# A change to a kernel

A Trainium2 kernel in raw Bass. Each change is traced through the code before it is run; then its result is given, and at the end why.

## The inputs

From the reference program:

~~~python
kernel_name = 'mk_decoder_postln_d1_seqx_r4_18b121'
~~~

The reference program's inputs, by name, type and shape:

~~~text
x: float32 [8, 112, 256]
ctx_1024: float32 [8, 375, 256]
mask_Bx1x1xS2_ff0: float32 [8, 1, 1, 375]
L0_attn_W1: float32 [256, 256]
L0_attn_b1: float32 [256]
L0_attn_W2: float32 [256, 256]
L0_attn_b2: float32 [256]
L0_attn_W3: float32 [256, 256]
L0_attn_b3: float32 [256]
L0_attn_W4: float32 [256, 256]
L0_attn_b4: float32 [256]
L0_xattn_cq_w: float32 [256, 256]
L0_xattn_cq_b: float32 [256]
L0_xattn_ck_w: float32 [256, 256]
L0_xattn_ck_b: float32 [256]
L0_xattn_cv_w: float32 [256, 256]
L0_xattn_cv_b: float32 [256]
L0_xattn_co_w: float32 [256, 256]
L0_xattn_co_b: float32 [256]
L0_xattn_co_g: float32 [256]
L0_xattn_co_be: float32 [256]
L0_xattn_sq_w: float32 [256, 256]
L0_xattn_sq_b: float32 [256]
L0_xattn_sk_w: float32 [256, 256]
L0_xattn_sk_b: float32 [256]
L0_xattn_sv_w: float32 [256, 256]
L0_xattn_sv_b: float32 [256]
L0_xattn_so_w: float32 [256, 256]
L0_xattn_so_b: float32 [256]
L0_xattn_so_g: float32 [256]
L0_xattn_so_be: float32 [256]
L0_xattn_fi_w: float32 [256, 1024]
L0_xattn_fi_b: float32 [1024]
L0_xattn_fo_w: float32 [1024, 256]
L0_xattn_fo_b: float32 [256]
L0_xattn_fo_g: float32 [256]
L0_xattn_fo_be: float32 [256]
L0_ffn_centroids: float32 [8, 256]
L0_ffn_gamma: float32 [8, 256]
L0_ffn_beta: float32 [8, 256]
L0_ffn_W1: float32 [8, 1024, 256]
L0_ffn_b1: float32 [8, 1024]
L0_ffn_W2: float32 [8, 256, 1024]
L0_ffn_b2: float32 [8, 256]
~~~

## The kernel

This version passes the check below. Parts that the changes do not touch are left out, as marked.

~~~python
import numpy as np
import concourse.bass as bass
from concourse import mybir
from contextlib import ExitStack, nullcontext
F32 = mybir.dt.float32
I32 = mybir.dt.int32
U32 = mybir.dt.uint32
ALU = mybir.AluOpType
ACT = mybir.ActivationFunctionType
AX = mybir.AxisListType
B, S, D, KX = 8, 112, 256, 375
H, HD = 16, 16
F, E = 1024, 8
C = D // 128
FC = F // 128
FEED = [((0, 1), 34.09), ((2, 3), 39.15), ((4, 5), 45.43), ((6,), 49.62), ((7,), 52.39)]
FN = max(len(batches) for batches, _ in FEED) * S
KP, KC = 125, 3
HG = 4
NG = H // HG
GROUPS = B * NG
HB = 128 // HD
VW = D + HD
EXTRA = (B * S - 1) // 128
TILES = E + EXTRA
XW = D + 4
ALPHA, TOKEN, MEAN, RSTD = range(D, XW)
NR = 6
RS, RP, RO = 4, 2, 2
EPS = 1e-5
FAR = 4096.0
ROUNDS = FC // RS
COLS = dict(b1=0, b2=2, b3=4, cqb=6, ckb=8, cvb=10, sqb=12, skb=14, svb=16, fib=18, cog=26, cobe=28,
            sog=30, sobe=32, gamma=34, beta=50, moeb1=66, cent=130)
NCOLS = 146
ROWS = ["b4", "cob", "cog", "cobe", "sob", "sog", "sobe", "fob", "fog", "fobe"]
WEIGHTS = ["W1", "W2", "W3", "W4", "cq", "ck", "cv", "co", "sq", "sk", "sv", "so"]
FIRST_START = (0.04, 0.04, 2, 2.72, 7.08, 8.99, 14.85, 18.96)
FIRST = {"aqk": -9.03, "av": -7.45, "as": -7.93, "at": -6.87, "apv": -5.86, "ay": -4.85, "ab": -3.9, "ax": -2.83}
CONTEXT_START = (-1.96, 4.6, 8.05, 13.28, 15.83, 20.93, 23.52, 28.12)
CONTEXT = {"ck": (-1.7, -1.7), "cv": (-1.7, -1.7, -1.7)}
CROSS = {"cq": (-1.54,), "cob": (6.16,), "cot": (6.59,), "cy": (8.39,), "cb": (9.26,),
         "cx": (10.77,)}
CROSS_GROUP = {"ct": (1.0, 1.0, 1.03), "cpv": (2.02,)}
SCORES = -0.3
HEADS = (-0.18, -0.04, 0.0, 0.0)
SELF_START = (11.0, 15.0, 19.0, 23.0, 27.0, 31.0, 35.0, 38.95)
SELF_PACE = (1.0, 1.11, 1.0, 1.0, 1.0, 1.0, 1.0, 0.94)
SELF = {"sqk": (0.28,), "sv": (3.48,), "sob": (8.36,), "sot": (9.79,), "sy": (10.8,),
        "sb": (11.46,), "sx": (12.47,)}
SELF_GROUP = {"ss": 2.01, "st": 3.08, "spv": 4.02}
FEED_STAGES = {"f1": 0.48, "f2": 1.7, "zf": 2.59, "zb": 3.99, "zn": 4.65, "zx": 4.74, "sc": 5.75, "rk": 6.76}
SEND = (40.92, 41.81, 45.97, 47.66, 55.71, 55.45, 56.62, 58.26)
def steps():
    due = []
    for u in range(B):
        due += [(FIRST_START[u] + lag, stage, u) for stage, lag in FIRST.items()]
        due += [(CONTEXT_START[u] + lag, stage, len(lags) * u + n) for stage, lags in CONTEXT.items() for n, lag in enumerate(lags)]
        due += [(NG * u + lag, stage, len(lags) * u + n) for stage, lags in CROSS.items() for n, lag in enumerate(lags)]
        due += [(SELF_START[u] + lag - (lag > NG and NG * (1 - SELF_PACE[u])), stage, len(lags) * u + n)
                for stage, lags in SELF.items() for n, lag in enumerate(lags)]
        due += [(SELF_START[u] + g * SELF_PACE[u] + lag, stage, u * NG + g) for stage, lag in SELF_GROUP.items() for g in range(NG)]
    for n in range(GROUPS):
        due.append((n + SCORES, "cs", n))
        due += [(n + lag, "cm", n * HG + j) for j, lag in enumerate(HEADS)]
        due += [(n + lag, stage, len(lags) * n + k) for stage, lags in CROSS_GROUP.items() for k, lag in enumerate(lags)]
    for q, (batches, start) in enumerate(FEED):
        due += [(start + FEED_STAGES["f1"], "f1", q * ROUNDS + h) for h in range(ROUNDS)]
        due += [(start + j + lag, stage, u) for j, u in enumerate(batches) for stage, lag in FEED_STAGES.items() if stage != "f1"]
    due += [(start, "al", u) for u, start in enumerate(SEND)]
    return [(stage, i) for _, stage, i in sorted(due, key=lambda d: d[0])]
STEPS = steps()
def number(increments):
    count, before = 0, {}
    for stage in STEPS:
        if stage[0] in increments:
            before[stage] = count
            count += increments[stage[0]]
    return before, count
OUT, N_OUT = number(dict(aqk=2, av=1, apv=1, ay=1, ax=1, ck=1, cv=1, cq=1, cpv=1, cob=1, cot=1, cy=1, cx=1,
                         sqk=2, sv=1, spv=1, sob=1, sot=1, sy=1, sx=1, f2=1, zx=1, sc=1, rk=1))
PT, _ = number({"as": 1, "at": 1, "ct": 1, "st": 1})
COPIED, _ = number({"at": 1, "ct": 1, "st": 1})
ROUND, _ = number({"cs": 1, "ss": 1, "f1": 1})
SCORED, _ = number({"cs": 1, "ss": 1, "f1": RS})
OPENED, N_NORM = number(dict(ay=1, cy=1, sy=1, f2=1, zf=1))
FINISHED, _ = number(dict(ab=1, cb=1, sb=1, zf=1, zb=1))
FINISHES = dict(ay="ab", cy="cb", sy="sb", f2="zf", zf="zb")
PROBS, _ = number({"as": 1, "cm": 1, "ss": HG})
NEGMAX, _ = number({"as": 1, "ss": 1})
NORMED, _ = number({"at": 1})
RESID, _ = number(dict(ab=1, cb=1, sb=1))
HIDDEN, _ = number({"f1": RS})
KEPT, _ = number({"cq": 1})
def decoder_layer(nc, xT, xrow, ctxT, mask, weights, fi, fo, cols, rows, b2rows, moe, x_slots, x_more, out):
    ctx = ExitStack()
    with ctx:
        def sb(name, shape, dt=F32):
            return ctx.enter_context(nc.sbuf_tensor(name, shape, dt))
        def sem(name):
            return ctx.enter_context(nc.semaphore(name))
        MOE_WORDS = E * 2 * C * F
        ARENA = 48834
        arena = sb("arena", [128, ARENA])
        top = [0]
        def take(words):
            top[0] += words
            assert top[0] <= ARENA, top
            return arena[:, top[0] - words:top[0]]
        def ring(words, shape, n=2):
            names, sizes = shape
            return take(n * words).rearrange(f"p (r {' '.join(names)}) -> p r {' '.join(names)}", r=n, **dict(zip(names, sizes)))
# ... lines 113 to 115 left out
        QTa, KTa, OTa = ring(C * S, rows_T), ring(C * S, rows_T), ring(C * S, rows_T)
        va = take(4 * D).rearrange("p (u v) -> p u v", u=4)
# ... lines 118 to 122 left out
        OTc = ring(C * S, rows_T, 1)
        keysT = take(2 * C * KX).rearrange("p (r c k) -> p r c k", r=2, c=C)
        context = take(2 * C * KX).rearrange("p (r c k) -> p r c k", r=2, c=C)
        values = take(2 * KC * VW).rearrange("p (r k v) -> p r k v", r=2, k=KC)
        masks = take(2 * KX).rearrange("p (r k) -> p r k", r=2)
        qzC = take(2 * C * 2 * S).rearrange("p (r c h s) -> p r c h s", r=2, c=C, h=2)
        probsC = take(2 * HG * KX).rearrange("p (r k) -> p r k", r=2 * HG)
        probsTC = take(2 * KC * HG * S).rearrange("p (r k n) -> p r k n", r=2, k=KC)
        headsTC = take(2 * NG * S).rearrange("p (r g s) -> p r g s", r=2, g=NG)
        headsC = take(D)
        cross_end = top[0]
        wS = take(4 * C * D).rearrange("p (w c n) -> p w c n", w=4, c=C)
        x2T = ring(C * S, rows_T)
        KTs, OTs = ring(C * S, rows_T), ring(C * S, rows_T, 1)
        vrows = take(2 * VW).rearrange("p (u v) -> p u v", u=2)
        qzS = take(2 * C * 2 * S).rearrange("p (r c h s) -> p r c h s", r=2, c=C, h=2)
        probsS = take(2 * HG * S).rearrange("p (r k) -> p r k", r=2 * HG)
        probsTS = take(2 * HG * S).rearrange("p (r k n) -> p r k n", r=2, k=1)
        headsTS = take(2 * NG * S).rearrange("p (r g s) -> p r g s", r=2, g=NG)
        headsS = take(D)
        take(max(0, MOE_WORDS - top[0]))
        self_end = top[0]
        fi_sb = take(C * F).rearrange("p (c f) -> p c f", c=C)
# ... lines 146 to 153 left out
        R = {name: spread[0:S, i] for i, name in enumerate(ROWS)}
        W = {name: (wA, wC, wS)[i // 4][:, i % 4] for i, name in enumerate(WEIGHTS)}
# ... lines 156 to 159 left out
        def take_late(words):
            late[0] += words
            assert late[0] <= ARENA
            return arena[:, late[0] - words:late[0]]
# ... lines 164 to 174 left out
        ident = sb("ident", [128, 128])
# ... lines 176 to 178 left out
        sums = {k: sb("sums" + k, [128, B, h]) for k, h in (("a", 1), ("c", H), ("s", H))}
        recips = {k: sb("recips" + k, [128, B, h]) for k, h in (("a", 1), ("c", H), ("s", H))}
# ... lines 181 to 215 left out
        scores = ctx.enter_context(nc.psum_tensor("bank_scores", [128, RS * 512], F32))
        score_bank = [scores[:, b * 512:(b + 1) * 512] for b in range(RS)]
        pt_bank = [ctx.enter_context(nc.psum_tensor(f"bank_pt{i}", [128, 512], F32)) for i in range(RP)]
        out_bank = [ctx.enter_context(nc.psum_tensor(f"bank_out{i}", [128, 512], F32)) for i in range(RO)]
        bank = [*score_bank, *pt_bank, *out_bank]
        def col(name, i=0, p=128):
            return consts[0:p, COLS[name] + i:COLS[name] + i + 1]
        w_first, w_second, w_third, w_cross, w_self, w_ffn = [sem(n) for n in "w_first w_second w_third w_cross w_self w_ffn".split()]
        consts_in, b4_in, rows_in, x_first_in, x_early_in, x_late_in, xrow_in, zero_in, moe_b2_in = [sem(n) for n in (
            "consts_in", "b4_in", "rows_in", "x_first_in", "x_early_in", "x_late_in", "xrow_in", "zero_in", "moe_b2_in")]
        ctx_in, mask_in = (sem("ctx_in0"), sem("ctx_in1")), (sem("mask_in0"), sem("mask_in1"))
        setup, setup_dve, pool_setup, biases_added = sem("setup"), sem("setup_dve"), sem("pool_setup"), sem("biases_added")
        (out_full, out_free, score_full, pt_full, pt_free, scores_masked, negmax_ready, probs_ready, probs_normed,
         stats_ready, vareps_ready, rstd_ready, norm_done, resid_ready, x1_biased, hidden_ready,
         dve_chain, pool_chain) = [sem(n) for n in (
            "out_full out_free score_full pt_full pt_free scores_masked negmax_ready probs_ready probs_normed "
            "stats_ready vareps_ready rstd_ready norm_done resid_ready x1_biased hidden_ready "
            "dve_chain pool_chain").split()]
        (e_chain, x5_stats, x5_vareps, x5_rstd, best_ready, exped, alphaed, picked, placed, scattered, totals, more_placed,
# ... lines 235 to 244 left out
        def pt_read(n):
            stage = stage_of_pt[n]
            return (probs_ready, PROBS[stage] + 1) if stage[0] == "as" else (pt_free, COPIED[stage] + 1)
        stage_of_round = {ROUND[stage]: stage for stage in ROUND}
        def bank_read(n, b):
            stage = stage_of_round[n]
            if stage[0] == "cs":
                return scores_masked, stage[1] * HG + b + 1
            if stage[0] == "ss":
                return probs_ready, PROBS[stage] + b + 1
            return hidden_ready, HIDDEN[stage] + b + 1
        def all_probs(kind, n):
            return PROBS["cm", n * HG + HG - 1] + 1 if kind == "c" else PROBS["ss", n] + HG
        def group(n):
            u, g = divmod(n, NG)
            return u, g, g // 2, g % 2
        def further_tiles(engine, experts=True):
            engine.wait_ge(more_placed, 3)
            loaded = [engine.value_load(tile_expert[0:1, c:c + 1], min_val=0, max_val=E - 1)
                      for c in (*range(EXTRA if experts else 0), EXTRA)]
            return loaded[-1], loaded[:-1]
        def when_used(engine, used, j):
            return engine.If(used > j - E) if j >= E else nullcontext()
# ... lines 268 to 314 left out
        def _(pe):
            mm = nc.tensor.matmul
            def out_slot(n):
                if n >= RO:
                    pe.wait_ge(out_free, n - RO + 1)
                return out_bank[n % RO]
            def score_slot(n, b):
                if n:
                    pe.wait_ge(*bank_read(n - 1, b))
                return score_bank[b]
            def pt_slot(n):
                if n >= RP:
                    pe.wait_ge(*pt_read(n - RP))
                return pt_bank[n % RP]
            def project_T(slot, w, src):
                dst = out_slot(slot)
                for m in range(C):
                    for k in range(C):
                        last = mm(dst[:, m * S:(m + 1) * S], w[:, k, m * 128:(m + 1) * 128], src[:, k], start=k == 0, stop=k == C - 1)
                last.then_inc(out_full, 1)
            def project_keys(slot, m, src):
                dst = out_slot(slot)
                for k in range(C):
                    last = mm(dst[:, 0:KX], W["ck"][:, k, m * 128:(m + 1) * 128], src[:, k], start=k == 0, stop=k == C - 1)
                last.then_inc(out_full, 1)
            def project_rows(slot, src, w, rows=S):
                dst = out_slot(slot)
                for k in range(C):
                    last = mm(dst[0:rows, 0:D], src[:, k], w[:, k], start=k == 0, stop=k == C - 1)
                last.then_inc(out_full, 1)
            def transposed_rows(slot, src):
                dst = out_slot(slot)
                for m in range(C):
                    last = nc.tensor.transpose(dst[:, m * S:(m + 1) * S], src[:, m * 128:(m + 1) * 128], ident[0:S, 0:S])
                last.then_inc(out_full, 1)
            pe.wait_ge(setup, 1)
            for stage, i in STEPS:
# ... lines 352 to 364 left out
                elif stage == "as":
                    pe.wait_ge(out_free, OUT["aqk", i] + 2)
                    dst = pt_slot(PT[stage, i])
                    for k in range(C):
                        last = mm(dst[0:S, 0:S], QTa[:, i % 2, k], KTa[:, i % 2, k], start=k == 0, stop=k == C - 1)
                    last.then_inc(pt_full, 1)
                elif stage == "at":
                    dst = pt_slot(PT[stage, i])
                    pe.wait_ge(probs_normed, NORMED[stage, i] + 1)
                    nc.tensor.transpose(dst[0:S, 0:S], probsA[0:S, i % 2], ident[0:S, 0:S]).then_inc(pt_full, 1)
                elif stage == "apv":
                    dst = out_slot(slot)
                    pe.wait_ge(pt_free, COPIED["at", i] + 1)
                    pe.wait_ge(out_free, OUT["av", i] + 1)
                    for m in range(C):
                        last = mm(dst[:, m * S:(m + 1) * S], va[0:S, i % 4, m * 128:(m + 1) * 128], probsTA[0:S, i % 2],
                                  start=True, stop=True)
                    last.then_inc(out_full, 1)
                elif stage in ("ay", "cy", "sy"):
                    of, src = {"a": ("apv", OTa), "c": ("cot", OTc), "s": ("sot", OTs)}[kind]
                    pe.wait_ge(out_free, OUT[of, i] + 1)
                    project_rows(slot, src[:, i % 2 if kind == "a" else 0], W[{"a": "W4", "c": "co", "s": "so"}[kind]])
                elif stage in ("ax", "cx", "sx", "zx"):
                    opened = {"a": "ay", "c": "cy", "s": "sy", "z": "zf"}[kind]
# ... lines 389 to 411 left out
                elif stage == "cs":
# ... lines 413 to 416 left out
                    for j in range(HG):
                        at = slice(32 * j, 32 * j + 32)
                        last = mm(score_bank[j][0:S, 0:KX], qzC[at, u % 2, m, p], keysT[at, u % 2, m], start=True, stop=True)
                    last.then_inc(score_full, 1)
                elif stage == "ss":
                    u, g, m, p = group(i)
                    pe.wait_ge(out_free, OUT["sqk", u] + 2)
                    score_slot(ROUND[stage, i], HG - 1)
                    for j in range(HG):
                        at = slice(32 * j, 32 * j + 32)
                        last = mm(score_bank[j][0:S, 0:S], qzS[at, u % 2, m, p], KTs[at, u % 2, m], start=True, stop=True)
                    last.then_inc(score_full, 1)
                elif stage in ("ct", "st"):
                    kc, kp, probs = (KC, KP, probsC) if kind == "c" else (1, S, probsS)
                    n, c = divmod(i, kc)
                    dst = pt_slot(PT[stage, i])
                    if c == 0:
                        pe.wait_ge(probs_ready, all_probs(kind, n))
                    for j in range(HG):
                        last = nc.tensor.transpose(dst[0:kp, j * S:(j + 1) * S],
                                                   probs[0:S, (n % 2) * HG + j, c * kp:(c + 1) * kp], ident[0:S, 0:S])
                    last.then_inc(pt_full, 1)
                elif stage in ("cpv", "spv"):
                    u, g = divmod(i, NG)
                    kc, kp, probsT = (KC, KP, probsTC) if kind == "c" else (1, S, probsTS)
                    dst = out_slot(slot)
                    pe.wait_ge(pt_free, COPIED[kind + "t", kc * i + kc - 1] + 1)
                    pe.wait_ge(out_free, OUT["cv", KC * u + KC - 1] + 1 if kind == "c" else OUT["sv", u] + 1)
                    for c in range(kc):
                        for j in range(HG):
                            v = values[0:kp, u % 2, c] if kind == "c" else vrows[0:kp, u % 2]
                            at = (g * HG + j) * HD
                            last = mm(dst[32 * j:32 * j + 32, 0:S], v[:, at:at + 32], probsT[0:kp, i % 2, c, j * S:(j + 1) * S],
                                      start=c == 0, stop=c == kc - 1)
                    last.then_inc(out_full, 1)
                elif stage in ("cob", "sob"):
                    pe.wait_ge(out_free, OUT[kind + "pv", NG * i + NG - 1] + 1)
                    dst = out_slot(slot)
                    headsT = headsTC if kind == "c" else headsTS
                    for g in range(NG):
                        last = nc.tensor.transpose(dst[0:S, g * 128:(g + 1) * 128], headsT[:, i % 2, g], ident[:, :])
                    last.then_inc(out_full, 1)
                elif stage in ("cot", "sot"):
                    pe.wait_ge(out_free, OUT[kind + "ob", i] + 1)
                    transposed_rows(slot, (headsC if kind == "c" else headsS)[0:S])
                elif stage == "f1":
                    q, h = divmod(i, ROUNDS)
                    batches = FEED[q][0]
                    if h == 0:
                        if q == 0:
                            pe.wait_ge(w_ffn, 32)
                        pe.wait_ge(out_free, OUT["sx", batches[-1]] + 1)
                    n = len(batches) * S
                    for b in range(RS):
# ... lines 471 to 546 left out
        def _(dve):
            v = nc.vector
            chain = [0]
            def link(ins):
                chain[0] += 1
                ins.then_inc(dve_chain, 1)
            def linked():
                dve.wait_ge(dve_chain, chain[0])
            dve.wait_ge(setup, 1)
            v.reduce_sum(qhead[:, :], ident[:, :].rearrange("p (h d) -> p h d", d=HD), axis=AX.X).then_inc(setup_dve, 1)
            dve.wait_ge(setup_dve, 1)
            v.reduce_sum(qmask[:, :], qhead[:, :].rearrange("p (r h) -> p h r", h=2), axis=AX.X).then_inc(setup_dve, 1)
            dve.wait_ge(setup_dve, 2)
            v.tensor_scalar(qmask[:, :], qmask[:, :], 1.0 / HD ** 0.5, None, ALU.mult).then_inc(setup_dve, 1)
            dve.wait_ge(setup_dve, 3)
            dve.wait_ge(setup, 6)
            dve.wait_ge(consts_in, 16)
            def full(n):
                dve.wait_ge(out_full, n + 1)
                return out_bank[n % RO]
            def open_norm(stage, i):
                k = OPENED[stage, i]
                if k >= NR:
                    was, wi = next(s for s, n in OPENED.items() if n == k - NR)
                    dve.wait_ge(norm_done, FINISHED[FINISHES[was], wi] + 1)
                    if was in ("cy", "sy"):
                        dve.wait_ge(out_full, OUT[was[0] + "x", wi] + 1)
                        dve.wait_ge(resid_ready, B + RESID[was[0] + "b", wi] + 1)
                return k
            def take_stats(k):
                v.bn_stats(stats[0:S, k % NR], ybuf[0:S, k % NR]).then_inc(dve_chain, 1)
                chain[0] += 1
                linked()
                v.bn_aggr(meanvar[0:S, k % NR], stats[0:S, k % NR]).then_inc(stats_ready, 1)
            for stage, i in STEPS:
# ... lines 582 to 606 left out
                        last.then_inc(out_free, 1)
                elif stage in ("av", "sv"):
                    src = full(slot)
                    dst = va[0:S, i % 4] if kind == "a" else vrows[0:S, i % 2, 0:D]
                    v.tensor_copy(dst, src[0:S, 0:D]).then_inc(out_free, 1)
                elif stage == "as":
                    n = PT[stage, i]
                    dve.wait_ge(pt_full, n + 1)
                    v.tensor_reduce(negmax["a"][0:S, i], pt_bank[n % RP][0:S, 0:S], AX.X, ALU.max, negate=True)\
                        .then_inc(negmax_ready, 1)
                elif stage == "at":
                    dve.wait_ge(probs_ready, PROBS["as", i] + 1)
                    link(v.reciprocal(recips["a"][0:S, i], sums["a"][0:S, i]))
                    linked()
                    v.tensor_scalar(probsA[0:S, i % 2], probsA[0:S, i % 2], recips["a"][0:S, i], None, ALU.mult)\
                        .then_inc(probs_normed, 1)
                elif stage in ("apv", "cot", "sot"):
                    src = full(slot)
                    dst, bias = {"a": (OTa, "b3"), "c": (OTc, "cvb"), "s": (OTs, "svb")}[kind]
                    r = i % 2 if kind == "a" else 0
                    v.tensor_scalar(dst[:, r, 0], src[:, 0:S], col(bias, 0), None, ALU.add)
                    v.tensor_scalar(dst[:, r, 1], src[:, S:2 * S], col(bias, 1), None, ALU.add).then_inc(out_free, 1)
                elif stage in ("ay", "cy", "sy", "f2"):
                    k = open_norm(stage, i)
                    src = full(slot)
                    made = {"ay": lambda: i, "cy": lambda: B + RESID["ab", i], "sy": lambda: B + RESID["cb", i],
                            "f2": lambda: B + RESID["sb", i]}[stage]()
                    dve.wait_ge(resid_ready, made + 1)
                    v.tensor_tensor(ybuf[0:S, k % NR], src[0:S, 0:D], resid[0:S, i], ALU.add).then_inc(out_free, 1)
                    dve.wait_ge(out_free, slot + 1)
                    take_stats(k)
# ... lines 638 to 654 left out
                elif stage == "ck":
                    u, m = divmod(i, C)
                    v.tensor_scalar(keysT[:, u % 2, m], full(slot)[:, 0:KX], col("ckb", m), None, ALU.add).then_inc(out_free, 1)
                elif stage == "cv":
                    u, c = divmod(i, KC)
                    v.tensor_copy(values[0:KP, u % 2, c, 0:D], full(slot)[0:KP, 0:D]).then_inc(out_free, 1)
                elif stage == "cm":
                    n, j = divmod(i, HG)
                    u, g, m, p = group(n)
# ... lines 664 to 666 left out
                    if j == 0 and n >= 2:
                        dve.wait_ge(pt_full, PT["ct", KC * (n - 1) - 1] + 1)
                    dve.wait_ge(score_full, SCORED["cs", n] + 1)
                    v.tensor_tensor_reduce(out=probsC[0:S, i % (2 * HG)], in0=score_bank[j][0:S, 0:KX], in1=masks[0:S, u % 2],
                                           scale=-1.0, scalar=3.0e38, op0=ALU.add, op1=ALU.min,
                                           accum_out=negmax["c"][0:S, u, at:at + 1]).then_inc(scores_masked, 1)
                elif stage == "ss":
                    u, g, m, p = group(i)
                    dve.wait_ge(score_full, SCORED[stage, i] + 1)
                    v.tensor_reduce(negmax["s"][0:S, u, g * HG:(g + 1) * HG],
                                    scores[0:S].rearrange("p (j s) -> p j s", j=HG)[:, :, 0:S], AX.X, ALU.max,
                                    negate=True).then_inc(negmax_ready, 1)
                elif stage in ("cpv", "spv"):
                    u, g = divmod(i, NG)
                    src = full(slot)
                    v.tensor_copy((headsTC if kind == "c" else headsTS)[:, u % 2, g], src[:, 0:S]).then_inc(out_free, 1)
                elif stage in ("cob", "sob"):
                    src = full(slot)
                    dve.wait_ge(probs_ready, all_probs(kind, NG * i + NG - 1))
                    link(v.reciprocal(recips[kind][0:S, i], sums[kind][0:S, i]))
                    linked()
                    v.tensor_tensor((headsC if kind == "c" else headsS)[0:S].rearrange("p (h d) -> p h d", d=HD),
                                    src[0:S, :].rearrange("p (h d) -> p h d", d=2 * HD)[:, :, 0:HD],
                                    recips[kind][0:S, i].unsqueeze(2).to_broadcast([S, H, HD]), ALU.mult).then_inc(out_free, 1)
                elif stage == "zf":
                    kf = OPENED["f2", i]
                    dve.wait_ge(rstd_ready, kf + 1)
# ... lines 694 to 696 left out
                    linked()
                    dve.wait_ge(x1_biased, KEPT["cq", i] + 1)
                    v.scalar_tensor_tensor(ybuf[0:S, k % NR], ybuf[0:S, kf % NR], rstd[0:S, kf % NR], x1[0:S, i],
                                           ALU.mult, ALU.add).then_inc(norm_done, 1)
                    dve.wait_ge(norm_done, FINISHED[stage, i] + 1)
                    take_stats(k)
# ... lines 703 to 746 left out
                def elink(ins):
                    ec[0] += 1
                    ins.then_inc(e_chain, 1)
                    dve.wait_ge(e_chain, ec[0])
# ... lines 751 to 772 left out
            def normalise_tile(j):
                dve.wait_ge(tile_in[j % 4], 16 * (j // 4 + 1))
                x = xs[:, j % 4]
                if j >= 2:
                    dve.wait_ge(t_xT_full, j - 1)
                v.tensor_scalar(xsn[:, j % 2], x[:, 0:D], x[:, MEAN:MEAN + 1], x[:, RSTD:RSTD + 1], ALU.subtract, ALU.mult)\
                    .then_inc(t_normed, 1)
                v.tensor_copy(tile_token[:, j:j + 1], x[:, TOKEN:TOKEN + 1])
# ... lines 781 to 809 left out
            def finish_tile(j):
                dve.wait_ge(t_rstd, j + 1)
                if j >= 2:
                    dve.wait_ge(y_sent[j % 2], 16 * (j // 2))
                v.tensor_scalar(ys[:, j % 2], yrow[:, j % 2], meanvar[:, j % NR, 0:1], rstd[:, j % NR], ALU.subtract, ALU.mult)\
                    .then_inc(t_y_ready, 1)
# ... lines 816 to 828 left out
        def _(act):
# ... lines 830 to 839 left out
            for stage, i in STEPS:
# ... lines 841 to 852 left out
                elif stage == "cm":
                    u, at = divmod(i, H)
                    act.wait_ge(scores_masked, i + 1)
                    a.activation(probsC[0:S, i % (2 * HG)], probsC[0:S, i % (2 * HG)], ACT.Exp, bias=negmax["c"][0:S, u, at:at + 1],
                                 scale=-1.0, accum_out=sums["c"][0:S, u, at:at + 1]).then_inc(probs_ready, 1)
                elif stage == "ss":
                    u, g, m, h = group(i)
                    if i >= 2:
                        act.wait_ge(pt_full, PT["st", i - 2] + 1)
                    act.wait_ge(negmax_ready, NEGMAX[stage, i] + 1)
                    for j in range(HG):
                        at = g * HG + j
                        a.activation(probsS[0:S, (i % 2) * HG + j], score_bank[j][0:S, 0:S], ACT.Exp,
                                     bias=negmax["s"][0:S, u, at:at + 1], accum_out=sums["s"][0:S, u, at:at + 1])\
                            .then_inc(probs_ready, 1)
                elif stage in ("ct", "st"):
                    kc, kp, probsT = (KC, KP, probsTC) if kind == "c" else (1, S, probsTS)
                    n, c = divmod(i, kc)
                    if n >= 2 and c == 0:
                        act.wait_ge(out_full, OUT[kind + "pv", n - 2] + 1)
                    act.wait_ge(pt_full, PT[stage, i] + 1)
                    a.activation(probsT[0:kp, n % 2, c], pt_bank[PT[stage, i] % RP][0:kp, 0:HG * S], ACT.Copy).then_inc(pt_free, 1)
                elif stage == "f1":
                    q, h = divmod(i, ROUNDS)
                    if h == 0 and q == 0:
                        act.wait_ge(zero_in, 16 * TILES)
                    elif h == 0 and q >= 2:
                        act.wait_ge(out_full, OUT["f2", FEED[q - 2][0][-1]] + 1)
                    n = len(FEED[q][0]) * S
                    for b in range(RS):
                        f = h * RS + b
                        act.wait_ge(score_full, SCORED[stage, i] + b + 1)
                        a.activation(hiddenT[:, q % 2, f, 0:n], score_bank[b][:, 0:n], ACT.Gelu, bias=col("fib", f))\
                            .then_inc(hidden_ready, 1)
# ... lines 887 to 890 left out
            for j in range(TILES):
# ... lines 892 to 894 left out
                with when_used(act, used, j):
                    if j >= 2:
                        act.wait_ge(t_y_full, j - 1)
                    for half in range(2):
                        act.wait_ge(t_hid_full, 2 * j + half + 1)
                        for f in range(4):
                            b = consts[:, bass.ds(expert[j] * FC + COLS["moeb1"] + half * 4 + f, 1)]
# ... lines 902 to 905 left out
        def _(pool):
            g = nc.gpsimd
            g.memset(ident[:, :], 0.0).then_inc(pool_setup, 1)
            pool.wait_ge(pool_setup, 1)
            g.affine_select(out=ident[:, :], in_=ident[:, :], compare_op=ALU.not_equal, fill=1.0, base=0, pattern=[[-1, 128]],
                            channel_multiplier=1).then_inc(setup, 1)
            g.memset(values[:, 0, :, D:], 0.0).then_inc(setup, 1)
            g.memset(values[:, 1, :, D:], 0.0).then_inc(setup, 1)
            g.memset(vrows[:, :, D:], 0.0).then_inc(setup, 1)
            g.memset(scal[:, 0:1], EPS).then_inc(setup, 1)
            g.memset(scal[:, 1:2], -0.5).then_inc(setup, 1)
            g.memset(zero, 0.0).then_inc(setup, 1)
            g.memset(scal[:, 2:3], EPS / 4).then_inc(setup, 1)
            g.memset(lower[:, :], 1.0).then_inc(pool_setup, 1)
            g.memset(ones[:, :], 1.0).then_inc(setup, 1)
            pool.wait_ge(pool_setup, 2)
            g.affine_select(out=lower[:, :], in_=lower[:, :], compare_op=ALU.is_gt, fill=0.0, base=0, pattern=[[1, S]],
                            channel_multiplier=-1).then_inc(setup, 1)
            g.iota(rev[:, :], pattern=[[-1, E]], base=E, channel_multiplier=0,
                   allow_small_or_imprecise_dtypes=True).then_inc(setup, 1)
            g.iota(thr[:, :, :], pattern=[[0, E], [128, EXTRA]], base=128, channel_multiplier=0,
                   allow_small_or_imprecise_dtypes=True).then_inc(setup, 1)
            g.iota(tidx[:, :, :], pattern=[[1, EXTRA], [0, E - 1]], base=0, channel_multiplier=0,
                   allow_small_or_imprecise_dtypes=True).then_inc(setup, 1)
# ... lines 930 to 939 left out
            def inverse_deviation(k, rows, stats_sem, ready_sem, n, eps=0):
                pool.wait_ge(stats_sem, n + 1)
                g.tensor_tensor(vareps[0:rows, k % NR], meanvar[0:rows, k % NR, 1:2], scal[0:rows, eps:eps + 1], ALU.add).then_inc(vareps_ready, 1)
                vareps_count[0] += 1
                pool.wait_ge(vareps_ready, vareps_count[0])
                g.tensor_tensor(rstd[0:rows, k % NR], vareps[0:rows, k % NR], scal[0:rows, 1:2], ALU.pow).then_inc(ready_sem, 1)
            pool.wait_ge(xrow_in, 16)
            pool.wait_ge(b4_in, 16)
            for u in range(B):
                g.tensor_tensor(resid[0:S, u], resid[0:S, u], R["b4"], ALU.add).then_inc(resid_ready, 1)
            pool.wait_ge(rows_in, 16)
            g.tensor_tensor(R["cobe"], R["cobe"], R["sob"], ALU.add).then_inc(biases_added, 1)
            g.tensor_tensor(R["sobe"], R["sobe"], R["fob"], ALU.add).then_inc(biases_added, 1)
            pool.wait_ge(biases_added, 2)
            chain = 0
            for stage, i in STEPS:
                if stage in FINISHES:
                    inverse_deviation(OPENED[stage, i], S, stats_ready, rstd_ready, OPENED[stage, i])
                elif stage == "ab":
                    pool.wait_ge(norm_done, FINISHED[stage, i] + 1)
                    g.tensor_tensor(resid[0:S, i], x1[0:S, i], R["cob"], ALU.add).then_inc(resid_ready, 1)
                elif stage == "cq":
                    pool.wait_ge(out_full, OUT["ax", i] + 1)
                    pool.wait_ge(resid_ready, B + RESID["ab", i] + 1)
                    g.tensor_tensor(x1[0:S, i], x1[0:S, i], R["fobe"], ALU.add).then_inc(x1_biased, 1)
                elif stage == "zn":
                    pool.wait_ge(x5_stats, i + 1)
                    g.tensor_tensor(xrows[0:S, i, RSTD:RSTD + 1], xrows[0:S, i, RSTD:RSTD + 1], scal[0:S, 0:1], ALU.add)\
                        .then_inc(x5_vareps, 1)
                    pool.wait_ge(x5_vareps, i + 1)
                    g.tensor_tensor(xrows[0:S, i, RSTD:RSTD + 1], xrows[0:S, i, RSTD:RSTD + 1], scal[0:S, 1:2], ALU.pow)\
                        .then_inc(x5_rstd, 1)
# ... lines 972 to 1004 left out
            for j in range(E - 2, TILES):
                with when_used(pool, used, j):
                    pool.wait_ge(y_sent[j % 2], 16 * (j // 2 + 1))
def kernel(**inputs):
    import concourse.bacc as bacc
    from concourse.bass_utils import run_bass_kernel_spmd
    a = {n: np.ascontiguousarray(v) for n, v in inputs.items()}
    at, xa, mo = "L0_attn_", "L0_xattn_", "L0_ffn_"
    def chunks(w):
        return w.reshape(-1, 128, w.shape[-1]).transpose(1, 0, 2)
    def columns(v):
        return v.reshape(-1, 128).T
    x = a["x"]
    quads = np.arange(D).reshape(C, 2, HG, HD).transpose(0, 2, 1, 3).reshape(-1)
    for n in ("cq", "ck", "sq", "sk"):
        a[xa + n + "_w"], a[xa + n + "_b"] = a[xa + n + "_w"][:, quads], a[xa + n + "_b"][quads]
    w = [a[at + n] for n in ("W1", "W2", "W3", "W4")]
    w += [a[xa + n + "_w"] for n in ("cq", "ck", "cv", "co", "sq", "sk", "sv", "so")]
    cols = [a[at + n] for n in ("b1", "b2", "b3")]
# ... lines 1024 to 1044 left out
    ap = {n: nc.dram_tensor(n, v.shape, mybir.dt.from_np(v.dtype), kind="ExternalInput").ap() for n, v in arrays.items()}
    x_slots = nc.dram_tensor("x_slots", ((E + B) * 128, XW), F32, kind="Internal").ap()
    x_more = nc.dram_tensor("x_more", ((EXTRA + B) * 128, XW), F32, kind="Internal").ap()
    out = nc.dram_tensor("out", (B * S + 256, D), F32, kind="ExternalOutput").ap()
# ... lines 1049 to 1052 left out
~~~

## The check

Each version is built for the chip and then run in the instruction-level simulator with its race detector on. The run must end, and the outputs must be finite and agree with the reference within bounds. A version can fail by a data race, a semaphore race, a deadlock, NaN or inf, wrong values, a read of memory that it has not written, or a refusal by the build. The simulator fills memory that was never written with NaN and refuses most reads of bytes that still belong to an earlier tile.

## Change 1, to the kernel above

~~~diff
--- before.py
+++ after.py
@@ -20,7 +20,7 @@
 NG = H // HG
 GROUPS = B * NG
 HB = 128 // HD
-VW = D + HD
+VW = 3 * D // 2
 EXTRA = (B * S - 1) // 128
 TILES = E + EXTRA
 XW = D + 4
@@ -29,6 +29,7 @@
 RS, RP, RO = 4, 2, 2
 EPS = 1e-5
 FAR = 4096.0
+RT = 4
 ROUNDS = FC // RS
 COLS = dict(b1=0, b2=2, b3=4, cqb=6, ckb=8, cvb=10, sqb=12, skb=14, svb=16, fib=18, cog=26, cobe=28,
             sog=30, sobe=32, gamma=34, beta=50, moeb1=66, cent=130)
@@ -39,16 +40,18 @@
 FIRST = {"aqk": -9.03, "av": -7.45, "as": -7.93, "at": -6.87, "apv": -5.86, "ay": -4.85, "ab": -3.9, "ax": -2.83}
 CONTEXT_START = (-1.96, 4.6, 8.05, 13.28, 15.83, 20.93, 23.52, 28.12)
 CONTEXT = {"ck": (-1.7, -1.7), "cv": (-1.7, -1.7, -1.7)}
-CROSS = {"cq": (-1.54,), "cob": (6.16,), "cot": (6.59,), "cy": (8.39,), "cb": (9.26,),
+CROSS = {"cq": (-1.54,), "cy": (8.39,), "cb": (9.26,),
          "cx": (10.77,)}
-CROSS_GROUP = {"ct": (1.0, 1.0, 1.03), "cpv": (2.02,)}
+CROSS_GROUP = {"cn": (0.6,), "ct": (1.0, 1.0, 1.03)}
+CROSS_HALF = (3.4, 5.4)
 SCORES = -0.3
 HEADS = (-0.18, -0.04, 0.0, 0.0)
 SELF_START = (11.0, 15.0, 19.0, 23.0, 27.0, 31.0, 35.0, 38.95)
 SELF_PACE = (1.0, 1.11, 1.0, 1.0, 1.0, 1.0, 1.0, 0.94)
-SELF = {"sqk": (0.28,), "sv": (3.48,), "sob": (8.36,), "sot": (9.79,), "sy": (10.8,),
+SELF = {"sqk": (0.28,), "sv": (3.48,), "sy": (10.8,),
         "sb": (11.46,), "sx": (12.47,)}
-SELF_GROUP = {"ss": 2.01, "st": 3.08, "spv": 4.02}
+SELF_GROUP = {"ss": 2.01, "sn": 2.6, "st": 3.08}
+SELF_HALF = (5.1, 7.1)
 FEED_STAGES = {"f1": 0.48, "f2": 1.7, "zf": 2.59, "zb": 3.99, "zn": 4.65, "zx": 4.74, "sc": 5.75, "rk": 6.76}
 SEND = (40.92, 41.81, 45.97, 47.66, 55.71, 55.45, 56.62, 58.26)
 def steps():
@@ -60,6 +63,8 @@
         due += [(SELF_START[u] + lag - (lag > NG and NG * (1 - SELF_PACE[u])), stage, len(lags) * u + n)
                 for stage, lags in SELF.items() for n, lag in enumerate(lags)]
         due += [(SELF_START[u] + g * SELF_PACE[u] + lag, stage, u * NG + g) for stage, lag in SELF_GROUP.items() for g in range(NG)]
+        due += [(NG * u + lag, "cpv", u * C + m) for m, lag in enumerate(CROSS_HALF)]
+        due += [(SELF_START[u] + lag * SELF_PACE[u], "spv", u * C + m) for m, lag in enumerate(SELF_HALF)]
     for n in range(GROUPS):
         due.append((n + SCORES, "cs", n))
         due += [(n + lag, "cm", n * HG + j) for j, lag in enumerate(HEADS)]
@@ -77,8 +82,8 @@
             before[stage] = count
             count += increments[stage[0]]
     return before, count
-OUT, N_OUT = number(dict(aqk=2, av=1, apv=1, ay=1, ax=1, ck=1, cv=1, cq=1, cpv=1, cob=1, cot=1, cy=1, cx=1,
-                         sqk=2, sv=1, spv=1, sob=1, sot=1, sy=1, sx=1, f2=1, zx=1, sc=1, rk=1))
+OUT, N_OUT = number(dict(aqk=2, av=1, apv=1, ay=1, ax=1, ck=1, cv=1, cq=1, cpv=1, cy=1, cx=1,
+                         sqk=2, sv=1, spv=1, sy=1, sx=1, f2=1, zx=1, sc=1, rk=1))
 PT, _ = number({"as": 1, "at": 1, "ct": 1, "st": 1})
 COPIED, _ = number({"at": 1, "ct": 1, "st": 1})
 ROUND, _ = number({"cs": 1, "ss": 1, "f1": 1})
@@ -89,6 +94,8 @@
 PROBS, _ = number({"as": 1, "cm": 1, "ss": HG})
 NEGMAX, _ = number({"as": 1, "ss": 1})
 NORMED, _ = number({"at": 1})
+RECIPS, _ = number({"cn": 1, "sn": 1})
+SCALED, _ = number({"cn": HG, "sn": HG})
 RESID, _ = number(dict(ab=1, cb=1, sb=1))
 HIDDEN, _ = number({"f1": RS})
 KEPT, _ = number({"cq": 1})
@@ -127,9 +134,7 @@
         masks = take(2 * KX).rearrange("p (r k) -> p r k", r=2)
         qzC = take(2 * C * 2 * S).rearrange("p (r c h s) -> p r c h s", r=2, c=C, h=2)
         probsC = take(2 * HG * KX).rearrange("p (r k) -> p r k", r=2 * HG)
-        probsTC = take(2 * KC * HG * S).rearrange("p (r k n) -> p r k n", r=2, k=KC)
-        headsTC = take(2 * NG * S).rearrange("p (r g s) -> p r g s", r=2, g=NG)
-        headsC = take(D)
+        probsTC = take(RT * KC * HG * S).rearrange("p (r k n) -> p r k n", r=RT, k=KC)
         cross_end = top[0]
         wS = take(4 * C * D).rearrange("p (w c n) -> p w c n", w=4, c=C)
         x2T = ring(C * S, rows_T)
@@ -137,9 +142,7 @@
         vrows = take(2 * VW).rearrange("p (u v) -> p u v", u=2)
         qzS = take(2 * C * 2 * S).rearrange("p (r c h s) -> p r c h s", r=2, c=C, h=2)
         probsS = take(2 * HG * S).rearrange("p (r k) -> p r k", r=2 * HG)
-        probsTS = take(2 * HG * S).rearrange("p (r k n) -> p r k n", r=2, k=1)
-        headsTS = take(2 * NG * S).rearrange("p (r g s) -> p r g s", r=2, g=NG)
-        headsS = take(D)
+        probsTS = take(RT * HG * S).rearrange("p (r k n) -> p r k n", r=RT, k=1)
         take(max(0, MOE_WORDS - top[0]))
         self_end = top[0]
         fi_sb = take(C * F).rearrange("p (c f) -> p c f", c=C)
@@ -225,10 +228,10 @@
             "consts_in", "b4_in", "rows_in", "x_first_in", "x_early_in", "x_late_in", "xrow_in", "zero_in", "moe_b2_in")]
         ctx_in, mask_in = (sem("ctx_in0"), sem("ctx_in1")), (sem("mask_in0"), sem("mask_in1"))
         setup, setup_dve, pool_setup, biases_added = sem("setup"), sem("setup_dve"), sem("pool_setup"), sem("biases_added")
-        (out_full, out_free, score_full, pt_full, pt_free, scores_masked, negmax_ready, probs_ready, probs_normed,
+        (out_full, out_free, score_full, pt_full, pt_free, scores_masked, negmax_ready, probs_ready, probs_normed, recips_ready, probs_scaled,
          stats_ready, vareps_ready, rstd_ready, norm_done, resid_ready, x1_biased, hidden_ready,
          dve_chain, pool_chain) = [sem(n) for n in (
-            "out_full out_free score_full pt_full pt_free scores_masked negmax_ready probs_ready probs_normed "
+            "out_full out_free score_full pt_full pt_free scores_masked negmax_ready probs_ready probs_normed recips_ready probs_scaled "
             "stats_ready vareps_ready rstd_ready norm_done resid_ready x1_biased hidden_ready "
             "dve_chain pool_chain").split()]
         (e_chain, x5_stats, x5_vareps, x5_rstd, best_ready, exped, alphaed, picked, placed, scattered, totals, more_placed,
@@ -381,8 +384,8 @@
                                   start=True, stop=True)
                     last.then_inc(out_full, 1)
                 elif stage in ("ay", "cy", "sy"):
-                    of, src = {"a": ("apv", OTa), "c": ("cot", OTc), "s": ("sot", OTs)}[kind]
-                    pe.wait_ge(out_free, OUT[of, i] + 1)
+                    of, src = {"a": (("apv", i), OTa), "c": (("cpv", C * i + 1), OTc), "s": (("spv", C * i + 1), OTs)}[kind]
+                    pe.wait_ge(out_free, OUT[of] + 1)
                     project_rows(slot, src[:, i % 2 if kind == "a" else 0], W[{"a": "W4", "c": "co", "s": "so"}[kind]])
                 elif stage in ("ax", "cx", "sx", "zx"):
                     opened = {"a": "ay", "c": "cy", "s": "sy", "z": "zf"}[kind]
@@ -431,34 +434,26 @@
                     n, c = divmod(i, kc)
                     dst = pt_slot(PT[stage, i])
                     if c == 0:
-                        pe.wait_ge(probs_ready, all_probs(kind, n))
+                        pe.wait_ge(probs_scaled, SCALED[kind + "n", n] + HG)
                     for j in range(HG):
                         last = nc.tensor.transpose(dst[0:kp, j * S:(j + 1) * S],
                                                    probs[0:S, (n % 2) * HG + j, c * kp:(c + 1) * kp], ident[0:S, 0:S])
                     last.then_inc(pt_full, 1)
                 elif stage in ("cpv", "spv"):
-                    u, g = divmod(i, NG)
+                    u, m = divmod(i, C)
                     kc, kp, probsT = (KC, KP, probsTC) if kind == "c" else (1, S, probsTS)
                     dst = out_slot(slot)
-                    pe.wait_ge(pt_free, COPIED[kind + "t", kc * i + kc - 1] + 1)
+                    pe.wait_ge(pt_free, COPIED[kind + "t", kc * (NG * u + 2 * m + 1) + kc - 1] + 1)
                     pe.wait_ge(out_free, OUT["cv", KC * u + KC - 1] + 1 if kind == "c" else OUT["sv", u] + 1)
-                    for c in range(kc):
-                        for j in range(HG):
-                            v = values[0:kp, u % 2, c] if kind == "c" else vrows[0:kp, u % 2]
-                            at = (g * HG + j) * HD
-                            last = mm(dst[32 * j:32 * j + 32, 0:S], v[:, at:at + 32], probsT[0:kp, i % 2, c, j * S:(j + 1) * S],
-                                      start=c == 0, stop=c == kc - 1)
+                    for p in range(2):
+                        for c in range(kc):
+                            for j in range(HG):
+                                v = values[0:kp, u % 2, c] if kind == "c" else vrows[0:kp, u % 2]
+                                at = ((m * HG + j) * 3 + p) * HD
+                                last = mm(dst[32 * j:32 * j + 32, 0:S], v[:, at:at + 32],
+                                          probsT[0:kp, (NG * u + 2 * m + p) % RT, c, j * S:(j + 1) * S],
+                                          start=p == 0 and c == 0, stop=p == 1 and c == kc - 1)
                     last.then_inc(out_full, 1)
-                elif stage in ("cob", "sob"):
-                    pe.wait_ge(out_free, OUT[kind + "pv", NG * i + NG - 1] + 1)
-                    dst = out_slot(slot)
-                    headsT = headsTC if kind == "c" else headsTS
-                    for g in range(NG):
-                        last = nc.tensor.transpose(dst[0:S, g * 128:(g + 1) * 128], headsT[:, i % 2, g], ident[:, :])
-                    last.then_inc(out_full, 1)
-                elif stage in ("cot", "sot"):
-                    pe.wait_ge(out_free, OUT[kind + "ob", i] + 1)
-                    transposed_rows(slot, (headsC if kind == "c" else headsS)[0:S])
                 elif stage == "f1":
                     q, h = divmod(i, ROUNDS)
                     batches = FEED[q][0]
@@ -564,6 +559,8 @@
             def full(n):
                 dve.wait_ge(out_full, n + 1)
                 return out_bank[n % RO]
+            def by_pair(v):
+                return v.rearrange("p (a x d) -> p a x d", x=3, d=HD)[:, :, 0::2]
             def open_norm(stage, i):
                 k = OPENED[stage, i]
                 if k >= NR:
@@ -607,8 +604,10 @@
                         last.then_inc(out_free, 1)
                 elif stage in ("av", "sv"):
                     src = full(slot)
-                    dst = va[0:S, i % 4] if kind == "a" else vrows[0:S, i % 2, 0:D]
-                    v.tensor_copy(dst, src[0:S, 0:D]).then_inc(out_free, 1)
+                    if kind == "a":
+                        v.tensor_copy(va[0:S, i % 4], src[0:S, 0:D]).then_inc(out_free, 1)
+                    else:
+                        v.tensor_copy(by_pair(vrows[0:S, i % 2]), src[0:S, 0:D].rearrange("p (a h d) -> p a h d", h=2, d=HD)).then_inc(out_free, 1)
                 elif stage == "as":
                     n = PT[stage, i]
                     dve.wait_ge(pt_full, n + 1)
@@ -620,12 +619,18 @@
                     linked()
                     v.tensor_scalar(probsA[0:S, i % 2], probsA[0:S, i % 2], recips["a"][0:S, i], None, ALU.mult)\
                         .then_inc(probs_normed, 1)
-                elif stage in ("apv", "cot", "sot"):
+                elif stage == "apv":
                     src = full(slot)
-                    dst, bias = {"a": (OTa, "b3"), "c": (OTc, "cvb"), "s": (OTs, "svb")}[kind]
-                    r = i % 2 if kind == "a" else 0
-                    v.tensor_scalar(dst[:, r, 0], src[:, 0:S], col(bias, 0), None, ALU.add)
-                    v.tensor_scalar(dst[:, r, 1], src[:, S:2 * S], col(bias, 1), None, ALU.add).then_inc(out_free, 1)
+                    v.tensor_scalar(OTa[:, i % 2, 0], src[:, 0:S], col("b3", 0), None, ALU.add)
+                    v.tensor_scalar(OTa[:, i % 2, 1], src[:, S:2 * S], col("b3", 1), None, ALU.add).then_inc(out_free, 1)
+                elif stage in ("cpv", "spv"):
+                    u, m = divmod(i, C)
+                    dst, bias = {"c": (OTc, "cvb"), "s": (OTs, "svb")}[kind]
+                    v.tensor_scalar(dst[:, 0, m], full(slot)[:, 0:S], col(bias, m), None, ALU.add).then_inc(out_free, 1)
+                elif stage in ("cn", "sn"):
+                    u, g = divmod(i, NG)
+                    dve.wait_ge(probs_ready, all_probs(kind, i))
+                    v.reciprocal(recips[kind][0:S, u, g * HG:(g + 1) * HG], sums[kind][0:S, u, g * HG:(g + 1) * HG]).then_inc(recips_ready, 1)
                 elif stage in ("ay", "cy", "sy", "f2"):
                     k = open_norm(stage, i)
                     src = full(slot)
@@ -657,7 +662,8 @@
                     v.tensor_scalar(keysT[:, u % 2, m], full(slot)[:, 0:KX], col("ckb", m), None, ALU.add).then_inc(out_free, 1)
                 elif stage == "cv":
                     u, c = divmod(i, KC)
-                    v.tensor_copy(values[0:KP, u % 2, c, 0:D], full(slot)[0:KP, 0:D]).then_inc(out_free, 1)
+                    v.tensor_copy(by_pair(values[0:KP, u % 2, c]), full(slot)[0:KP, 0:D].rearrange("p (a h d) -> p a h d", h=2, d=HD))\
+                        .then_inc(out_free, 1)
                 elif stage == "cm":
                     n, j = divmod(i, HG)
                     u, g, m, p = group(n)
@@ -676,18 +682,6 @@
                     v.tensor_reduce(negmax["s"][0:S, u, g * HG:(g + 1) * HG],
                                     scores[0:S].rearrange("p (j s) -> p j s", j=HG)[:, :, 0:S], AX.X, ALU.max,
                                     negate=True).then_inc(negmax_ready, 1)
-                elif stage in ("cpv", "spv"):
-                    u, g = divmod(i, NG)
-                    src = full(slot)
-                    v.tensor_copy((headsTC if kind == "c" else headsTS)[:, u % 2, g], src[:, 0:S]).then_inc(out_free, 1)
-                elif stage in ("cob", "sob"):
-                    src = full(slot)
-                    dve.wait_ge(probs_ready, all_probs(kind, NG * i + NG - 1))
-                    link(v.reciprocal(recips[kind][0:S, i], sums[kind][0:S, i]))
-                    linked()
-                    v.tensor_tensor((headsC if kind == "c" else headsS)[0:S].rearrange("p (h d) -> p h d", d=HD),
-                                    src[0:S, :].rearrange("p (h d) -> p h d", d=2 * HD)[:, :, 0:HD],
-                                    recips[kind][0:S, i].unsqueeze(2).to_broadcast([S, H, HD]), ALU.mult).then_inc(out_free, 1)
                 elif stage == "zf":
                     kf = OPENED["f2", i]
                     dve.wait_ge(rstd_ready, kf + 1)
@@ -868,10 +862,10 @@
                 elif stage in ("ct", "st"):
                     kc, kp, probsT = (KC, KP, probsTC) if kind == "c" else (1, S, probsTS)
                     n, c = divmod(i, kc)
-                    if n >= 2 and c == 0:
-                        act.wait_ge(out_full, OUT[kind + "pv", n - 2] + 1)
+                    if n >= RT and c == 0:
+                        act.wait_ge(out_full, OUT[kind + "pv", (n - RT) // 2] + 1)
                     act.wait_ge(pt_full, PT[stage, i] + 1)
-                    a.activation(probsT[0:kp, n % 2, c], pt_bank[PT[stage, i] % RP][0:kp, 0:HG * S], ACT.Copy).then_inc(pt_free, 1)
+                    a.activation(probsT[0:kp, n % RT, c], pt_bank[PT[stage, i] % RP][0:kp, 0:HG * S], ACT.Copy).then_inc(pt_free, 1)
                 elif stage == "f1":
                     q, h = divmod(i, ROUNDS)
                     if h == 0 and q == 0:
@@ -909,9 +903,9 @@
             pool.wait_ge(pool_setup, 1)
             g.affine_select(out=ident[:, :], in_=ident[:, :], compare_op=ALU.not_equal, fill=1.0, base=0, pattern=[[-1, 128]],
                             channel_multiplier=1).then_inc(setup, 1)
-            g.memset(values[:, 0, :, D:], 0.0).then_inc(setup, 1)
-            g.memset(values[:, 1, :, D:], 0.0).then_inc(setup, 1)
-            g.memset(vrows[:, :, D:], 0.0).then_inc(setup, 1)
+            g.memset(values[:, 0], 0.0).then_inc(setup, 1)
+            g.memset(values[:, 1], 0.0).then_inc(setup, 1)
+            g.memset(vrows[:, :], 0.0).then_inc(setup, 1)
             g.memset(scal[:, 0:1], EPS).then_inc(setup, 1)
             g.memset(scal[:, 1:2], -0.5).then_inc(setup, 1)
             g.memset(zero, 0.0).then_inc(setup, 1)
@@ -953,8 +947,16 @@
             pool.wait_ge(biases_added, 2)
             chain = 0
             for stage, i in STEPS:
+                kind = stage[0]
                 if stage in FINISHES:
                     inverse_deviation(OPENED[stage, i], S, stats_ready, rstd_ready, OPENED[stage, i])
+                elif stage in ("cn", "sn"):
+                    u, at = divmod(i, NG)
+                    probs = probsC if kind == "c" else probsS
+                    pool.wait_ge(recips_ready, RECIPS[stage, i] + 1)
+                    for j in range(HG):
+                        p = probs[0:S, (i % 2) * HG + j]
+                        g.tensor_scalar(p, p, recips[kind][0:S, u, at * HG + j:at * HG + j + 1], None, ALU.mult).then_inc(probs_scaled, 1)
                 elif stage == "ab":
                     pool.wait_ge(norm_done, FINISHED[stage, i] + 1)
                     g.tensor_tensor(resid[0:S, i], x1[0:S, i], R["cob"], ALU.add).then_inc(resid_ready, 1)
@@ -1015,9 +1017,6 @@
     def columns(v):
         return v.reshape(-1, 128).T
     x = a["x"]
-    quads = np.arange(D).reshape(C, 2, HG, HD).transpose(0, 2, 1, 3).reshape(-1)
-    for n in ("cq", "ck", "sq", "sk"):
-        a[xa + n + "_w"], a[xa + n + "_b"] = a[xa + n + "_w"][:, quads], a[xa + n + "_b"][quads]
     w = [a[at + n] for n in ("W1", "W2", "W3", "W4")]
     w += [a[xa + n + "_w"] for n in ("cq", "ck", "cv", "co", "sq", "sk", "sv", "so")]
     cols = [a[at + n] for n in ("b1", "b2", "b3")]
~~~

### Trace

1. Hunks in order.
 - `VW` goes from 272 to 384, and `RT = 4` is new.
 - Stages `cob`, `cot`, `sob`, `sot` go. `cn`, `sn` are new. `cpv`, `spv` become two per batch, at `CROSS_HALF` and `SELF_HALF`.
 - `OUT` is renumbered. `RECIPS` and `SCALED` are new.
 - `probsTC` and `probsTS` get `RT` slots. `headsTC`, `headsC`, `headsTS`, `headsS` go.
 - Semaphores `recips_ready`, `probs_scaled` are new.
 - PE: `cy/sy` wait on `cpv`/`spv`, `ct/st` wait on `probs_scaled`, and `cpv/spv` accumulate two groups.
 - DVE: `by_pair` writes of V, new `cn/sn`, and `cpv/spv` write `OTc`/`OTs` directly.
 - ACT: the ring wait uses `RT`. Pool: whole-slot memsets, and `cn/sn` scale the probabilities. Host: the `quads` permutation goes.

2. V layout and head order. `by_pair` views 384 columns as 8 pairs × 3 × 16 and takes thirds 0 and 2, so pair a holds head 2a, zeros, head 2a+1. With `at = ((m * HG + j) * 3 + p) * HD`, m=0, j=0 gives columns 0:32 (head 0, zeros) for p=0 and 16:48 (zeros, head 1) for p=1. The last, m=1, j=3, p=1, is 352:384, exactly `VW`. Without `quads`, partition 32j+16p of chunk m is head 8m+2j+p, and group (m, p), slot j scores that same head. The accumulated output is in natural order, so the arithmetic agrees.

3. PSUM accumulation. Is `start=p == 0 and c == 0` safe with four j in one bank? Each j writes partitions 32j..32j+31, its own quadrant. The Trainium skill (PSUM page) says a first matmul clears bits over the bank times the quadrants it writes, so the four groups do not disturb each other. For `spv`, kc=1: p=0 starts, p=1 adds. Closed.

4. Initial values. The memsets now cover all of `values` and `vrows`. The order of increments on `setup` is ident 1, values 2 and 3, vrows 4, scal 5 and 6, and DVE has `dve.wait_ge(setup, 6)` before its first V write. The third that stays zero is written before it is read.

5. Normalising. DVE `cn` waits `all_probs(kind, i)`, which covers four ACT accumulations of the group. Pool waits `RECIPS[stage, i] + 1` and makes four in-place `tensor_scalar` calls on SBUF with a [S,1] scalar. PE `ct` waits `SCALED[kind + "n", n] + HG`. For group 0 of a stream that is its start count plus 4, all from one engine. Reuse of `probsC` in `cm` waits for the last `ct` of group n-2, which itself follows Pool's scaling; `probsS` waits on `st` i-2 in the same way. These hold.

6. Transposed ring. Slot `n % 4`; `ct` n=4 waits `OUT["cpv", 0] + 1`, and cpv 0 read groups 0 and 1. n=6 waits cpv 1; n=31 waits index 13, u=6 m=1, groups 26 and 27. The order in `STEPS` supports it: ct 4 at 5.0 after cpv 0 at 3.4, ct 6 at 7.0 after cpv 1 at 5.4. In the self stream the tight batch is u=1: spv at 15+5.1·1.11=20.661 and 22.881, and the reusing `st` at 22.08 and 24.08. No cycle appears here.

7. V slots. cv for u=4 is at 15.83-1.7=14.13, after cpv(2,1) at 13.4; u=6 at 21.82 follows cpv(4,1) at 21.4. PE runs them in that order and DVE waits `out_full`, so the old V is no longer read.

8. `OTc = ring(C * S, rows_T, 1)` has one slot. The DVE line is `v.tensor_scalar(dst[:, 0, m], full(slot)[:, 0:S], ...)`, and PE reads `src[:, ... else 0]` in `cy`. Is the slot still needed when overwritten? cpv(u,0) stands at 4u+3.4 and cy(u-1) at 4u+4.39. For u=1 that is 7.4 against 8.39, so batch 1's chunk 0 is written before batch 0's `cy`. The removed `cot` stood at 4u+6.59, after that `cy`.

9. Is that pair ordered or not? Between them PE runs ct of group 7 at 8.0, waiting on `probs_scaled`, which follows DVE's `cn` at 7.6, which comes after the DVE write at 7.4 in DVE's FIFO queue. So the write is ordered before the read: `cy` of batch 0 multiplies batch 1's chunk 0 with its own chunk 1. That is wrong data on every schedule, for u=1 to 7.

10. `OTs` also has one slot. spv(1,0) at 20.661 precedes sy(0) at 21.8, and st(1,3) at 21.41 orders them through sn(1,3) at 20.93; wrong data again. Next pair: sy(1) is at 15+10.8+0.44=26.24, since `SELF_PACE[1]` is 1.11. spv(2,0) is at 24.1 and spv(2,1) at 19+7.1=26.1, both before it.

11. What lies between 26.1 and 26.24? st(3,0) is at 26.08, ss(3,1) at 26.01, ct of group 25 at 26.0 to 26.03; the next are ck and cv of batch 7 at 26.42, cq at 26.46, sv(3) at 26.48, cn and sn at 26.6. Nothing falls inside. So spv(2,1) has output number n-1 and sy(1) number n.

12. PE at sy(1) waits `OUT["spv", 3] + 1`, the older batch's half, and `out_free` for number n-2 from `out_slot`. Neither covers n-1. DVE for n-1 waits only `out_full` of spv(2,1), then writes `OTs[:, 0, 1]`. PE meanwhile issues sy(1), whose k=1 matmul reads `OTs[:, 0, 1]`. No semaphore orders the write and the read in either direction. This is an unordered write and read of the same SBUF bytes, independent of timing.

13. Remaining places. The arena grows by 2208 words before `cross_end` and shrinks by 32 after it; `take(max(0, MOE_WORDS - top[0]))` can absorb growth, but the total needs left-out lines. The `ay` path keeps `apv` and `OTa` with two slots, unchanged. The removed `cob/cot` waits leave no dangling `OUT` key in the printed lines.

14. Weighing. Two faults share one cause: the single-slot `OTc` and `OTs` are now filled before the previous batch's output projection. The ordered overwrites give wrong values, seen only when outputs are compared at the end. The sy(1) against spv(2,1) pair is unordered on every schedule, and the race detector works while the kernel runs, so it should be met first. Forecast: a data race on `OTs`, with wrong values as the alternative.

Verdict before the run: it fails with a data race (chance of passing: 3 in 100).

### Result

The version failed with a data race.

~~~text
RaceCondition: Single-core race (core 0)
WRITE(arena) without proper synchronization with prior op READ(arena) which is PE instruction #1176, but this WRITE is only synchronized with PE instructions through #1174.
Prior Instruction I-1890 :  PE Matmult out=[dt.float32@bank_out0_set:[[512, 112], [1, 256]]] in=[dt.float32@arena_set+26942:[[48834, 128], [1, 256]], dt.float32@arena_set+28206:[[48834, 128], [1, 112]]] start_tensor_calc=False stop_tensor_calc=True tile_size=(128, 128) tile_position=(0, 0)  update:S[out_full]++1
Current Instruction I-4675 : DVE TensorScalarPtr wait:S[out_full]>=130 out=[dt.float32@arena_set+28206:[[48834, 128], [1, 112]]] in=[dt.float32@bank_out1_set:[[512, 128], [1, 112]], dt.float32@consts_set+17:[[146, 128], [1, 1]]] op0=AluOpType.add reverse0=False op1=AluOpType.bypass reverse1=False apply_transpose=False is_tensor_scalar_addr=False is_scalar_tensor_tensor=False is_tensor_tensor_scan=False negate_second_output=False  update:S[out_free]++1
~~~

## Trying a fix

Step 12 found it: `spv(2,1)` is the write waiting for `out_full` 130, and `sy(1)`'s k=1 matmul is PE #1176, beyond #1174. Steps 8 to 10 give the same slip for `OTc`; reordering `STEPS` cures both without arena growth.

~~~diff
--- before.py
+++ after.py
@@ -44,13 +44,13 @@
          "cx": (10.77,)}
 CROSS_GROUP = {"cn": (0.6,), "ct": (1.0, 1.0, 1.03)}
-CROSS_HALF = (3.4, 5.4)
+CROSS_HALF = (4.7, 5.4)
 SCORES = -0.3
 HEADS = (-0.18, -0.04, 0.0, 0.0)
 SELF_START = (11.0, 15.0, 19.0, 23.0, 27.0, 31.0, 35.0, 38.95)
 SELF_PACE = (1.0, 1.11, 1.0, 1.0, 1.0, 1.0, 1.0, 0.94)
-SELF = {"sqk": (0.28,), "sv": (3.48,), "sy": (10.8,),
+SELF = {"sqk": (0.28,), "sv": (3.48,), "sy": (9.6,),
         "sb": (11.46,), "sx": (12.47,)}
 SELF_GROUP = {"ss": 2.01, "sn": 2.6, "st": 3.08}
-SELF_HALF = (5.1, 7.1)
+SELF_HALF = (6.2, 7.1)
 FEED_STAGES = {"f1": 0.48, "f2": 1.7, "zf": 2.59, "zb": 3.99, "zn": 4.65, "zx": 4.74, "sc": 5.75, "rk": 6.76}
 SEND = (40.92, 41.81, 45.97, 47.66, 55.71, 55.45, 56.62, 58.26)
~~~

Each half now follows the previous batch's projection: 4u+4.7 against 4u+4.39; tightest self pair 25.2 against 25.04. Its `out_full` wait therefore counts that projection. Ring reuse stays later: 5.0 for `ct`, 22.08 against 21.882 for `st`. Recounting `NR` finds each sixth opening after the finish it awaits. The space total is unchanged. The left-out arena reuse remains the main risk; passing is likely. Chance of passing: 80 in 100.

The patched version passed the check.

The pass confirms that the new order removes the reported pair and gives right values with one slot each for `OTc` and `OTs`; it was not run on a chip. This cures the fault, with no wait or slot added. It gives up filling a first half before the previous batch's projection. No run tested `CROSS_HALF` apart from the two self lines, so neither part is proven alone. Of the steps that the try names for `OTc`, only 8 and 9 concern it; step 10 is about `OTs`.

## Why change 1 failed

The rule that decides the case comes from the message: an overwrite must be ordered after the earlier read.

Before the change, `sot` filled `OTs` at lag 9.79. The previous batch's `sy`, about four units before this batch's own, already stood before it in `STEPS`, so the DVE wait in `full(slot)` counted that read as well. `cot` protected `OTc` in the same way.

A chip would be harmed too: the code has spv(2,0), number 126, freed before sy(1), so sy(1) reads batch 2's chunk 0.

The trace in hindsight. The forecast was right. Steps 10 to 12 decided it, and they hold. Step 2's "scores that same head" rests partly on left-out `qzC`/`qzS` lines, and step 13's arena total stays open there; the failing version did get through the build. The second fault, `OTc` overwritten early in step 9, stands earlier in the schedule than the reported pair, but it is ordered, so the race message does not report it. The patched version lacks it: cpv(u,0) at 4u+4.7 comes after the previous batch's `cy`.

To carry over. When a change moves the write of a reused buffer earlier in a schedule table, place every write and the last read of the old contents on the table, with per-batch pace, and find what orders each write after that read.
